# A change to a kernel

A Trainium2 kernel in raw Bass. Each change is traced through the code before it is run; then its result is given, and at the end why.

## The inputs

The reference program's inputs, by name, type and shape:

~~~text
x: float32 [4, 96, 256, 256]
L0_conv_Wv: float32 [96, 96]
L0_conv_bv: float32 [96]
L0_conv_Wqk: float32 [192, 96]
L0_conv_bqk: float32 [192]
L0_conv_Wm1: float32 [2, 256]
L0_conv_bm1: float32 [256]
L0_conv_Wm2: float32 [256, 3]
L0_conv_bm2: float32 [3]
L0_conv_Wdw: float32 [96, 1, 5, 5]
L0_conv_bdw: float32 [96]
L0_conv_Wp: float32 [96, 96]
L0_conv_bp: float32 [96]
L0_ffn_W1: float32 [384, 96]
L0_ffn_b1: float32 [384]
L0_ffn_W2: float32 [96, 384]
L0_ffn_b2: float32 [96]
~~~

## The kernel

This version passes the check below. Parts that the changes do not touch are left out, as marked.

~~~python
from contextlib import ExitStack
import concourse.bass as bass
from concourse import mybir
F32, BF16, F16, F8 = mybir.dt.float32, mybir.dt.bfloat16, mybir.dt.float16, mybir.dt.float8e5
ALU = mybir.AluOpType
ACT = mybir.ActivationFunctionType
AX_X = mybir.AxisListType.X
B, C, H, W = 4, 96, 256, 256
HEADS, HD, WS, SS = 3, 32, 8, 4
HID = 384
BAND = 32
PLAIN = H // BAND - 1
SCALE = HD ** -0.5
EPS_LN, EPS_TOK = 1e-6, 1e-5
TR, TC, OC = 4, 30, 26
# ... lines 16 to 20 left out
ROWS, ROWS_WRAP = 36, 40
UNITS, UNITS_WRAP = ROWS // 2, ROWS_WRAP // 2
NCH = BAND // 2
GC = 4
LAG = 5
UN = 16
STEPS = UN + LAG + 4
# ... lines 28 to 30 left out
VH = HD + 1
def build(nc, x, wqk, wv, wva, wp, bp, bdw, w1, b1, w2, b2, ident, shifts, wdw, rel, wm1, wm2, bm2, ones, masks, out):
    ctx = ExitStack()
    with ctx:
        def sb(name, shape, dt=F32):
            return ctx.enter_context(nc.sbuf_tensor(name, shape, dt))
        def sem(name):
            return ctx.enter_context(nc.semaphore(name))
        conv_m = sb("conv_m", [TIN, 2, C, TOUT])
        xh = sb("xh", [C + 1, ROWS_WRAP // TR, XW, TR])
        area_vz = sb("area_vz", [128, C * 100])
        work = sb("work", [128, 10032])
        wqk_s = sb("wqk_s", [C + 1, 2 * C])
        wv_s = sb("wv_s", [C + 1, TIN])
        wva_s = sb("wva_s", [C + 1, HEADS * VH])
        wp_s = sb("wp_s", [C, C])
        cols = sb("cols", [128, 16])
        w1_s = sb("w1_s", [C, HID], F16)
        w2_s = sb("w2_s", [128, 3, C], F8)
# ... lines 50 to 59 stand in the diff
        v_c = area_vz[0:TIN, :].rearrange("p (c r t) -> p c r t", c=C, r=10)
        z = area_vz[0:C, 0:BAND * W].rearrange("p (r w) -> p r w", w=W)
        used = [0]
        def cut(n, dt=F32):
            a = used[0]
            used[0] += n
# ... lines 66 to 84 stand in the diff
        assert used[0] <= 10032
        h8 = [h.rearrange("p t c -> p (t c)").bitcast(F8).rearrange("p (t c b) -> p t c b", t=4, b=2)[:, :, :, 1]
              for h in h16]
        xres = [area_vz[0:C, BAND * W + 512 * k:BAND * W + 512 * k + 512] for k in range(2)]
        hid = area_vz[:, 0:8192].rearrange("p (k n) -> p k n", k=2)
        used[0] = 0
        rel_s = cut(4096)[0:3, :]
        wm1_s = cut(256)[0:3, :]
        wm2_s = cut(8)[:, 0:6].rearrange("p (k h) -> p k h", k=2)
        shifts_s = cut(2 * TR * SHL)[0:25, :].rearrange("p (k n) -> p k n", k=2 * TR)
        wdw_s = cut(C)[0:25, :]
        w1_f = cut(HID)[0:C, :]
        w1_8 = cut(C, F8)[0:C, :]
# ... lines 98 to 104 stand in the diff
        s_arrived = sem("s_arrived")
# ... lines 106 to 114 stand in the diff
        s_ve = [sem(f"s_v_stored{k}") for k in range(3)]
        s_cv = [sem("s_conv_even"), sem("s_conv_odd")]
        s_ce = [sem("s_conv_stored_act"), sem("s_conv_stored_dve")]
# ... lines 118 to 133 stand in the diff
            "z16", "z8", "ffn2", "o16", "o16_biased", "out_ready"))
        s_st = [sem(f"s_stored{k}") for k in range(2)]
        counted = range(s_z_free.num, s_st[1].num + 1)
        block = ctx.enter_context(nc.Block())
        def over_bands(eng, body):
            with eng.Fori(0, B) as img:
                with eng.Fori(0, PLAIN) as sup:
                    body(img, sup, False)
                body(img, PLAIN, True)
# ... lines 143 to 146 left out
        def z_rows(c):
            return z[:, 2 * c:2 * c + 2, :].rearrange("p r w -> p (r w)")
        def chunks(n):
            return [c if 0 <= c < NCH else None for c in (n - LAG - d for d in range(5))]
# ... lines 151 to 154 left out
        def z_parts(wrap, bank, ro, c0, n, nt):
# ... lines 156 to 158 left out
            for a, b, m in ([(0, 0, 7), (8, 7, 1)] if wrap else [(0, 0, 8)]):
# ... lines 160 to 166 left out
                if nfull < nt:
                    at = OC * nfull + c0
                    yield rows[:, b:b + m, ro, at:at + n].rearrange("p r c -> p c r"), src[:, :, a:a + m, nfull]
        @block.sync
        def _(sp):
# ... lines 172 to 175 left out
            for dst, src in loads:
                sp.dma_start(dst if isinstance(dst, bass.AP) else dst[:], src).then_inc(s_weights, 16)
            sp.wait_ge(s_setup_done, 1)
            sp.sem_inc(s_z_free, 1)
            def rows_of(t, img, first, n=2):
                return t[img, :, bass.ds(first, n), :].rearrange("c r w -> c (r w)")
            def body(img, sup, wrap):
                if wrap:
                    units = [[(BAND * PLAIN + 2 + 2 * u, 2)] for u in range(15)] + \
                        [[(H - 2, 1), (H - 3, 1)], [(2, 1), (1, 1)], [(0, 2)], [(2, 2)], [(4, 2)]]
# ... lines 186 to 196 stand in the diff
                sp.sem_clear(s_arrived)
                for e in s_go.values():
                    sp.sem_inc(e, 1)
                def row_of(c):
                    return 2 * (c - NCH + 2) if wrap and c >= NCH - 2 else sup * BAND + SS + 2 * c
                for n in range(STEPS):
                    load, store = chunks(n + 1)[0], chunks(n)[4]
                    if load is not None:
                        if load >= 2:
                            sp.wait_ge(s_t, load - 1)
                        sp.dma_start(xres[load % 2], rows_of(x, img, row_of(load))).then_inc(s_xres[load % 2], 16)
                    if store is not None:
                        sp.wait_ge(s_ob, store + 1)
                        sp.dma_start(rows_of(out, img, row_of(store)), z_rows(store)).then_inc(s_st[store % 2], 16)
                for k in range(2):
                    sp.wait_ge(s_st[k], 16 * NCH // 2)
                sp.sem_inc(s_z_free, 1)
            over_bands(sp, body)
        @block.tensor
        def _(pe):
            mm, tp = nc.tensor.matmul, nc.tensor.transpose
# ... lines 218 to 231 left out
            for ab in range(2):
                for o in range(TOUT):
# ... lines 234 to 237 left out
                    ro, co = divmod(o, OC)
                    at = SH0 - (TR * co + ro)
                    last = mm(ps[0:TIN, 4 + grp % 2, C * (n % 4):C * (n % 4) + C],
                              shifts_s[:, TR * ab + ro, at:at + TIN], wdw_s, start=True, stop=True)
                    if n % 4 == 3:
                        last.then_inc(s_band, 1)
            pe.wait_ge(s_setup_done, 1)
# ... lines 245 to 270 stand in the diff
                for tr in range(ntr):
                    for part, (a, n) in enumerate(v_parts):
                        if tr >= 2:
                            pe.wait_ge(s_ve[part], tr - 1)
                        for t in range(n):
                            c0 = OC * (a + t)
                            last = mm(ps[0:TIN, [4, 6, 2][part] + tr % 2, TIN * t:TIN * t + TIN],
                                      xh[:, tr, c0:c0 + TC, :].rearrange("p c r -> p (c r)"), wv_s[:], start=True, stop=True)
                        last.then_inc(s_v[part], 1)
                for part in range(3):
                    pe.wait_ge(s_ve[part], ntr)
# ... lines 282 to 294 left out
                for i, (ro, c0, n, nt) in enumerate(pixel_groups(wrap)):
# ... lines 296 to 298 left out
                    for o in range(n):
                        last = tp(ps[0:C, 4 + 2 * e + (i // 2) % 2, m * o:m * o + m], conv_o[0:m, OC * ro + c0 + o, :],
                                  ident_s[0:m, 0:m])
                    last.then_inc(s_ct[e], 1)
                meet(pe, "pe")
                reader = {}
# ... lines 305 to 405 stand in the diff
            def copy(o, i, scale=1.0):
                return nc.scalar.activation(o, i, ACT.Copy, scale=scale)
# ... lines 408 to 411 left out
            act.wait_ge(s_setup_done, 1)
            def body(img, sup, wrap):
# ... lines 414 to 437 stand in the diff
                    for part in (0, 2):
                        a, n = v_parts[part]
                        act.wait_ge(s_v[part], tr + 1)
                        src = ps[0:TIN, [4, 6, 2][part] + tr % 2, 0:TIN * n].rearrange("p (t c) -> p c t", t=n)
                        copy(v_c[:, :, tr, a:a + n], src[:, 0:C, :]).then_inc(s_ve[part], 1)
                m = (ntr - 1) * NT
                for g in range(0, NCG, 2):
                    act.wait_ge(s_cv[0], g // 2 + 1)
                    copy(conv_o[0:m, :, GC * g:GC * g + GC],
                         ps[0:m, (g // 2) % 2, 0:GC * TOUT].rearrange("p (c o) -> p o c", c=GC)).then_inc(s_ce[0], 1)
                for i, (ro, c0, n, nt) in enumerate(pixel_groups(wrap)):
                    if i % 2 == 0:
                        act.wait_ge(s_ct[0], i // 2 + 1)
                        for dst, src in z_parts(wrap, 4 + (i // 2) % 2, ro, c0, n, nt):
# ... lines 452 to 503 stand in the diff
            v = nc.vector
            links = [0]
            def link(ins):
# ... lines 507 to 515 stand in the diff
            v.tensor_copy(bias8[0:C, 3:4], cols[0:C, 2:3], saturate=False)
            v.tensor_copy(w2_s[:], w2_f, saturate=False)
            link(v.tensor_copy(w1_8, w1_f, saturate=False))
            v.tensor_copy(w1_s[:], w1_8)
            v.tensor_copy(cols[:, 9:12], bias8[:, 0:3])
            v.tensor_copy(cols[0:C, 8:9], bias8[0:C, 3:4])
            dve.wait_ge(s_bias, 1)
            link(v.tensor_copy(table[:, 0, :, :], ps[:, 2, 0:192].rearrange("p (m h) -> p h m", h=HEADS)))
            for t in range(3):
                v.tensor_tensor(table[:, t + 1, :, :], table[:, 0, :, :],
                                masks_s[:, t:t + 1, :].broadcast_to([128, HEADS, 64]), ALU.add)
            for grp in range(2 * TOUT // 4):
                ab, o = divmod(4 * grp, TOUT)
                dve.wait_ge(s_band, grp + 1)
                v.tensor_copy(conv_m[:, ab, :, o:o + 4],
# ... lines 531 to 537 stand in the diff
                dve.wait_ge(link_sem, base + 1)
# ... lines 539 to 550 stand in the diff
                                           small[:, k, 7, t:t + 1], ALU.subtract, ALU.mult, **kind)
                last.then_inc(done, 1)
            def body(img, sup, wrap):
# ... lines 554 to 572 stand in the diff
                for tr in range(ntr):
                    dve.wait_ge(s_v[1], tr + 1)
# ... lines 575 to 581 left out
                for i, (ro, c0, n, nt) in enumerate(pixel_groups(wrap)):
                    if i % 2:
                        dve.wait_ge(s_ct[1], i // 2 + 1)
                        for dst, src in z_parts(wrap, 6 + (i // 2) % 2, ro, c0, n, nt):
                            last = v.tensor_scalar(dst, src, cols[0:C, 1:2], None, ALU.add)
# ... lines 587 to 614 stand in the diff
                        last = biased(0, 3 if g == 3 else 4, 2 if rows else 0)
                        if g == 3:
                            last = biased(3, 4, 3 if rows else 1)
# ... lines 618 to 657 stand in the diff
                                zz = z[:, 8 * r:8 * r + 8, c0_:c0_ + src.shape[-1]]
                            else:
                                zz = z[:, 8 * r:8 * r + 8, c0_:c0_ + 8 * nw].rearrange("p r (w c) -> p w r c", w=nw)
                            return v.tensor_tensor(zz, src, zz, ALU.add)
                        if g < 3:
                            last = add(64 * g + SS, 8, turned)
                        else:
                            add(64 * g + SS, 7, turned[:, 0:7, :, :])
                            add(W - SS, 1, turned[:, 7, :, 0:SS])
                            last = add(0, 1, turned[:, 7, :, SS:WS])
                        last.then_inc(s_za, 1)
                    if c4 is not None:
                        dve.wait_ge(s_o16, c4 + 1)
                        v.tensor_scalar(o16, o16, cols[0:C, 8:9], None, ALU.add).then_inc(s_o16b, 1)
            over_bands(dve, body)
        @block.gpsimd
        def _(pool):
# ... lines 675 to 681 stand in the diff
                                    (WRAP0, W - 10, 12), (WRAP0 + 12, 2, 4)]:
                    last = gp.tensor_copy(xh[0:C, 0:ng, dst:dst + n, :].rearrange("p g c r -> p g (c r)"),
# ... lines 684 to 686 left out
                meet(pool, "pool")
# ... lines 688 to 694 stand in the diff
                        pieces = [(0, 2, 2 * r, 2), (2, 4, 2 * r + 1, 0), (6, 2, 2 * r + 2, 0)]
                    dst = xw[n % 2].rearrange("p (w r c) -> p w r c", w=8, r=8)
                    for a, nr, rg, ri in pieces:
                        src = xh[:, rg, :, ri:ri + nr]
                        p0 = 2 + SS + 64 * g
                        nw = 6 if g == 3 else 8
                        last = gp.tensor_copy(dst[:, 0:nw, a:a + nr, :],
                                              src[:, p0:p0 + 8 * nw, :].rearrange("p (w c) r -> p w r c", w=nw))
                        if g == 3:
                            last = gp.tensor_copy(dst[:, 6:8, a:a + nr, :],
                                                  src[:, WRAP0:WRAP0 + 16, :].rearrange("p (w c) r -> p w r c", w=2))
                    last.then_inc(s_xw, 1)
                stage(0)
# ... lines 708 to 722 stand in the diff
                        gp.tensor_tensor(z_rows(c4), z_rows(c4), o16, ALU.add).then_inc(s_ob, 1)
                pool.sem_inc(s_psum_free, 1)
            over_bands(pool, body)
def _constants(np):
# ... lines 727 to 731 left out
    zone = np.zeros((H, W), np.float32)
# ... lines 733 to 740 left out
    last = H // WS - 1
# ... lines 742 to 782 left out
~~~

## The check

Each version is built for the chip and then run in the instruction-level simulator with its race detector on. The run must end, and the outputs must be finite and agree with the reference within bounds. A version can fail by a data race, a semaphore race, a deadlock, NaN or inf, wrong values, a read of memory that it has not written, or a refusal by the build. The simulator fills memory that was never written with NaN and refuses most reads of bytes that still belong to an earlier tile.

## Change 1, to the kernel above

~~~diff
--- before.py
+++ after.py
@@ -50,10 +50,11 @@
         ident_s = sb("ident_s", [128, 128])
         identh_s = sb("identh_s", [128, 128], F16)
         table = sb("table", [128, 4, HEADS, 64])
-        stats = sb("stats", [128, 4, 4, 6])
-        small = sb("small", [128, 4, 8, 4])
+        stats = sb("stats", [128, 5, 4, 6])
+        small = sb("small", [128, 5, 8, 4])
+        power = sb("power", [128, 4])
         rowmax = sb("rowmax", [128, 12])
-        rden = sb("rden", [128, 12])
+        rden = sb("rden", [128, 2, 6])
         bias8 = sb("bias8", [128, 4], F8)
         ones_s = sb("ones_s", [1, 64])
         bm2_s = sb("bm2_s", [1, HEADS])
@@ -66,19 +67,19 @@
             v = work[:, a:a + n]
             return v if dt == F32 else v.bitcast(dt)
         conv_o = work[0:9 * NT, 0:TOUT * C].rearrange("p (o c) -> p o c", c=C)
-        xin = [cut(512)[0:C, :] for _ in range(2)]
-        xn = [cut(384).rearrange("p (t c) -> p t c", t=4) for _ in range(2)]
+        xin = [cut(512)[0:C, :] for _ in range(3)]
+        xn = [cut(384).rearrange("p (t c) -> p t c", t=4) for _ in range(3)]
         used[0] = 0
         xw = [cut(512)[0:C + 1, :] for _ in range(2)]
         q_s = cut(512)[0:C, :]
         k_s = cut(512)[0:C, :]
         p_s = cut(768).rearrange("p (h j m) -> p h j m", h=HEADS, j=4)
-        pt_s = cut(1536)[0:64, :].rearrange("p (h j m) -> p h j m", h=HEADS, j=4)
-        v_s = [cut(8 * 99)[0:64, :].rearrange("p (w d) -> p w d", w=8) for _ in range(2)]
+        pt_s = cut(768).rearrange("p (i m) -> p i m", i=2 * HEADS)
+        v_s = [cut(4 * 99).rearrange("p (w d) -> p w d", w=4) for _ in range(2)]
         o_s = cut(384).rearrange("p (j c) -> p j c", j=4)
         h16 = [cut(192, F16).rearrange("p (t c) -> p t c", t=4) for _ in range(2)]
         ht = [cut(256, F16)[0:C, :] for _ in range(2)]
-        y16 = cut(768, F16).rearrange("p (j n) -> p j n", j=3)
+        y16 = [cut(768, F16).rearrange("p (j n) -> p j n", j=3) for _ in range(2)]
         z8 = [cut(384, F8).rearrange("p (j n) -> p j n", j=3) for _ in range(2)]
         o16 = cut(256, F16)[0:C, :]
         tq = [cut(512)[0:C, :] for _ in range(2)]
@@ -98,7 +99,7 @@
         w2_f = cut(3 * C).rearrange("p (j c) -> p j c", j=3)
         masks_s = cut(192).rearrange("p (k m) -> p k m", k=3)
         ps = ctx.enter_context(nc.psum_tensor("ps", [128, 8, 512], F32))
-        psh = ps[:, 7, 0:256].bitcast(F16)
+        psh = ps[:, 3, 0:256].bitcast(F16)
         s_weights, s_setup_link, s_setup_done = sem("s_weights"), sem("s_setup_link"), sem("s_setup_done")
         s_hid, s_hid_e, s_bias = sem("s_hidden"), sem("s_hidden_stored"), sem("s_bias")
         s_band, s_band_e = sem("s_banded"), sem("s_banded_stored")
@@ -106,9 +107,8 @@
         s_go = {e: sem(f"s_go_{e}") for e in ("pe", "act", "dve", "pool")}
         s_z_free = sem("s_z_free")
         s_psum_free = sem("s_psum_free")
-        s_xin = [sem(f"s_xin{k}") for k in range(2)]
-        s_xt, s_stat, s_std, s_xn, s_xna, s_back = (sem(f"s_{n}") for n in (
-            "x_turned", "x_statistics", "x_deviation", "x_normal", "x_normal_act", "x_turned_back"))
+        s_xin = [sem(f"s_xin{k}") for k in range(3)]
+        s_xt, s_stat, s_xn, s_xna, s_back = (sem(f"s_{n}") for n in ("x_turned", "x_statistics", "x_normal", "x_normal_act", "x_turned_back"))
         s_link, s_rl, s_nm = sem("s_statistics_link"), sem("s_x_rstd"), sem("s_x_minus_mean_rstd")
         s_xh, s_pad = sem("s_xh"), sem("s_pad")
         s_v = [sem(f"s_v{k}") for k in range(3)]
@@ -118,16 +118,16 @@
         s_ct = [sem("s_conv_turned_even"), sem("s_conv_turned_odd")]
         s_ze = [sem("s_z_stored_act"), sem("s_z_stored_dve")]
         s_h16z = sem("s_h16_zero")
-        s_xw, s_q, s_k, s_va, s_vb = sem("s_xw"), sem("s_q"), sem("s_k"), sem("s_va"), sem("s_vb")
-        s_qe, s_ke, s_vae, s_vbe = sem("s_q_stored"), sem("s_k_stored"), sem("s_va_stored"), sem("s_vb_stored")
+        s_xw, s_q, s_k, s_va = sem("s_xw"), sem("s_q"), sem("s_k"), sem("s_va")
+        s_qe, s_ke, s_vae = sem("s_q_stored"), sem("s_k_stored"), sem("s_va_stored")
         s_s, s_sb, s_mx, s_sub, s_p = (sem(f"s_{n}") for n in (
             "scores", "scores_biased", "rowmax", "scores_minus_max", "probs"))
         s_pt, s_pte = sem("s_probs_turned"), sem("s_probs_turned_stored")
         s_o, s_rden, s_oe, s_ot, s_za = (sem(f"s_{n}") for n in (
             "attended", "denominators", "attended_scaled", "attended_turned", "z_added"))
         s_xres = [sem(f"s_xres{k}") for k in range(2)]
-        s_pr, s_t, s_tc, s_tt, s_tst, s_tsd, s_tr, s_h8, s_hp, s_ht = (sem(f"s_{n}") for n in (
-            "projected", "t", "t_kept", "t_turned", "t_statistics", "t_deviation", "t_rstd", "h8", "h_turned", "h_stored"))
+        s_pr, s_t, s_tc, s_tt, s_tst, s_tr, s_h8, s_hp, s_ht = (sem(f"s_{n}") for n in (
+            "projected", "t", "t_kept", "t_turned", "t_statistics", "t_rstd", "h8", "h_turned", "h_stored"))
         s_tlink = sem("s_t_statistics_link")
         s_f1, s_y = sem("s_ffn1"), sem("s_y16")
         s_z16, s_z8, s_f2, s_o16, s_o16b, s_ob = (sem(f"s_{n}") for n in (
@@ -186,11 +186,11 @@
                 else:
                     units = [[(sup * BAND + 2 + 2 * u, 2)] for u in range(UNITS)]
                 for u, parts in enumerate(units):
-                    if u >= 2:
-                        sp.wait_ge(s_xt, u - 1)
+                    if u >= 3:
+                        sp.wait_ge(s_xt, u - 2)
                     at = 0
                     for first, n in parts:
-                        sp.dma_start(xin[u % 2][:, at * W:(at + n) * W], rows_of(x, img, first, n)).then_inc(s_xin[u % 2], 16)
+                        sp.dma_start(xin[u % 3][:, at * W:(at + n) * W], rows_of(x, img, first, n)).then_inc(s_xin[u % 3], 16)
                         at += n
                 sp.wait_ge(s_arrived, 4)
                 sp.sem_clear(counted)
@@ -245,26 +245,26 @@
             def body(img, sup, wrap):
                 nu = UNITS_WRAP if wrap else UNITS
                 pe.wait_ge(s_psum_free, 1)
-                came = [0, 0]
-                for u in range(nu + 1):
+                came = [0, 0, 0]
+                for u in range(nu + 2):
                     if u < nu:
-                        k = u % 2
+                        k = u % 3
                         came[k] += 32 if wrap and u in (15, 16) else 16
                         pe.wait_ge(s_xin[k], came[k])
-                        if u >= 2:
-                            pe.wait_ge(s_xn, u - 1)
-                            pe.wait_ge(s_xna, u - 1)
+                        if u >= 3:
+                            pe.wait_ge(s_xn, u - 2)
+                            pe.wait_ge(s_xna, u - 2)
                         for t in range(4):
-                            last = tp(ps[:, k + 4 * (t // 2), C * t:C * t + C], xin[k][:, 128 * t:128 * t + 128], ident_s[0:C, 0:C])
+                            last = tp(ps[:, k + 3 * (t // 2), C * t:C * t + C], xin[k][:, 128 * t:128 * t + 128], ident_s[0:C, 0:C])
                         last.then_inc(s_xt, 1)
-                    if u >= 1:
-                        k = (u - 1) % 2
-                        pe.wait_ge(s_xn, u)
-                        pe.wait_ge(s_xna, u)
-                        if u >= 3:
-                            pe.wait_ge(s_xh, u - 2)
+                    if u >= 2:
+                        i = u - 2
+                        pe.wait_ge(s_xn, i + 1)
+                        pe.wait_ge(s_xna, i + 1)
+                        if i >= 2:
+                            pe.wait_ge(s_xh, i - 1)
                         for t in range(4):
-                            last = tp(ps[0:C, 2 + k, 128 * t:128 * t + 128], xn[k][:, t, :], ident_s[:])
+                            last = tp(ps[0:C, 6 + i % 2, 128 * t:128 * t + 128], xn[i % 3][:, t, :], ident_s[:])
                         last.then_inc(s_back, 1)
                 pe.wait_ge(s_pad, 1)
                 ntr = (ROWS_WRAP if wrap else ROWS) // TR
@@ -305,101 +305,100 @@
                 def free(bank):
                     if bank in reader:
                         pe.wait_ge(*reader[bank])
-                pe.wait_ge(s_h16z, 1)
-                for n in range(STEPS):
-                    k, back = n % 2, n - 1 if 1 <= n <= UN else None
+                for n in range(-1, STEPS):
+                    back = n - 1 if 1 <= n <= UN else None
                     c0, c1, c2, c3, c4 = chunks(n)
-                    if n < UN:
-                        pe.wait_ge(s_xw, n + 1)
-                        free(3)
-                        mm(ps[0:C, 3, :], wqk_s[:, 0:C], xw[k], start=True, stop=True).then_inc(s_q, 1)
-                        reader[3] = s_qe, n + 1
-                        free(4)
-                        mm(ps[0:C, 4, :], wqk_s[:, C:2 * C], xw[k], start=True, stop=True).then_inc(s_k, 1)
-                        reader[4] = s_ke, n + 1
-                    if back is not None:
-                        pe.wait_ge(s_p, back + 1)
-                        for h in range(HEADS):
-                            free(5 + h)
-                            for j in range(4):
-                                last = tp(ps[0:64, 5 + h, 128 * j:128 * j + 128], p_s[:, h, j, :], ident_s[:])
-                            last.then_inc(s_pt, 1)
-                            reader[5 + h] = s_pte, 3 * back + h + 1
-                    if n < UN:
-                        free(3)
-                        for w in range(4):
-                            last = mm(ps[0:64, 3, 99 * w:99 * w + 99], xw[k][:, 64 * w:64 * w + 64], wva_s[:], start=True, stop=True)
-                        last.then_inc(s_va, 1)
-                        reader[3] = s_vae, n + 1
-                        free(4)
-                        for w in range(4):
-                            last = mm(ps[0:64, 4, 99 * w:99 * w + 99], xw[k][:, 64 * (w + 4):64 * (w + 4) + 64], wva_s[:],
-                                      start=True, stop=True)
-                        last.then_inc(s_vb, 1)
-                        reader[4] = s_vbe, n + 1
-                    if c0 is not None:
-                        pe.wait_ge(s_za, 4 * (c0 // 4) + 4)
-                        free(5)
-                        mm(ps[0:C, 5, :], wp_s[:], z_rows(c0), start=True, stop=True).then_inc(s_pr, 1)
-                        reader[5] = s_t, c0 + 1
-                    if c1 is not None:
-                        pe.wait_ge(s_t, c1 + 1)
-                        free(6)
-                        for t in range(4):
-                            last = tp(ps[:, 6, C * t:C * t + C], tq[c1 % 2][:, 128 * t:128 * t + 128], ident_s[0:C, 0:C])
-                        last.then_inc(s_tt, 1)
-                        reader[6] = s_h8, c1 + 1
-                    if n < UN:
+                    if 0 <= n < UN:
                         pe.wait_ge(s_qe, n + 1)
                         pe.wait_ge(s_ke, n + 1)
-                        if n >= 2:
-                            pe.wait_ge(s_sb, n - 1)
+                        free(2)
                         for w in range(8):
+                            half, j = (w // 2) % 2, 2 * (w // 4) + w % 2
                             for h in range(HEADS):
-                                at = 256 * k + 64 * (w // 2)
-                                last = mm(ps[64 * (w % 2):64 * (w % 2) + 64, h, at:at + 64],
+                                last = mm(ps[64 * half:64 * half + 64, h, 64 * j:64 * j + 64],
                                           q_s[32 * h:32 * h + 32, 64 * w:64 * w + 64],
                                           k_s[32 * h:32 * h + 32, 64 * w:64 * w + 64], start=True, stop=True)
                         last.then_inc(s_s, 1)
-                    if c2 is not None:
-                        pe.wait_ge(s_h8, c2 + 1)
-                        free(7)
-                        for t in range(4):
-                            last = tp(psh[0:C, 128 * t:128 * t + 128], h16[c2 % 2][:, t, :], identh_s[:])
-                        last.then_inc(s_hp, 1)
-                        reader[7] = s_ht, c2 + 1
-                    if back is not None:
-                        pe.wait_ge(s_vae, back + 1)
-                        pe.wait_ge(s_vbe, back + 1)
-                        pe.wait_ge(s_pte, 3 * back + 3)
-                        free(3)
-                        for h in range(HEADS):
-                            for w in range(8):
-                                half, j = w % 2, w // 2
-                                last = mm(ps[64 * half:64 * half + 64, 3, 99 * j + VH * h:99 * j + VH * h + VH],
-                                          pt_s[:, h, j, 64 * half:64 * half + 64], v_s[back % 2][:, w, VH * h:VH * h + VH],
-                                          start=True, stop=True)
-                        last.then_inc(s_o, 1)
-                        reader[3] = s_oe, back + 1
+                        reader[0] = reader[1] = reader[2] = s_sb, n + 1
                     if c3 is not None:
                         pe.wait_ge(s_ht, c3 + 1)
-                        for j, bank in enumerate((4, 5, 7)):
+                        for j, bank in enumerate((5, 3, 4)):
                             free(bank)
                             mm(ps[:, bank, :], w1_s[:, 128 * j:128 * j + 128], ht[c3 % 2], start=True, stop=True).then_inc(s_f1, 1)
                             reader[bank] = s_y, 3 * c3 + j + 1
                     if back is not None:
+                        pe.wait_ge(s_vae, back + 1)
+                        pe.wait_ge(s_pte, 2 * back + 2)
+                        free(7)
+                        free(5)
+                        for h in range(HEADS):
+                            for w in range(8):
+                                a, half, jp = w // 4, (w // 2) % 2, w % 2
+                                last = mm(ps[64 * half:64 * half + 64, 5 + 2 * jp, 99 * a + VH * h:99 * a + VH * h + VH],
+                                          pt_s[64 * jp:64 * jp + 64, 2 * h + a, 64 * half:64 * half + 64],
+                                          v_s[back % 2][64 * jp:64 * jp + 64, 2 * a + half, VH * h:VH * h + VH],
+                                          start=True, stop=True)
+                        last.then_inc(s_o, 1)
+                        reader[5] = reader[7] = s_oe, back + 1
+                    if c2 is not None:
+                        pe.wait_ge(s_h8, c2 + 1)
+                        free(3)
+                        if c2 == 0:
+                            pe.wait_ge(s_h16z, 1)
+                        for t in range(4):
+                            last = tp(psh[0:C, 128 * t:128 * t + 128], h16[c2 % 2][:, t, :], identh_s[:])
+                        last.then_inc(s_hp, 1)
+                        reader[3] = s_ht, c2 + 1
+                    if c0 is not None:
+                        pe.wait_ge(s_za, 4 * (c0 // 4) + 4)
+                        free(4)
+                        mm(ps[0:C, 4, :], wp_s[:], z_rows(c0), start=True, stop=True).then_inc(s_pr, 1)
+                        reader[4] = s_t, c0 + 1
+                    if n + 1 < UN:
+                        k = (n + 1) % 2
+                        pe.wait_ge(s_xw, n + 2)
+                        free(0)
+                        mm(ps[0:C, 0, :], wqk_s[:, 0:C], xw[k], start=True, stop=True).then_inc(s_q, 1)
+                        reader[0] = s_qe, n + 2
+                        free(1)
+                        mm(ps[0:C, 1, :], wqk_s[:, C:2 * C], xw[k], start=True, stop=True).then_inc(s_k, 1)
+                        reader[1] = s_ke, n + 2
+                        free(2)
+                        for i in range(4):
+                            last = mm(ps[:, 2, 99 * i:99 * i + 99], xw[k][:, 128 * i:128 * i + 128], wva_s[:], start=True, stop=True)
+                        last.then_inc(s_va, 1)
+                        reader[2] = s_vae, n + 2
+                    if back is not None:
                         pe.wait_ge(s_oe, back + 1)
+                        turned = ps[0:C, 7, :].rearrange("p (a b c q) -> p a b c q", a=2, b=2, c=2)
                         for j in range(4):
-                            last = tp(ps[0:C, 3, 128 * j:128 * j + 128], o_s[:, j, :], ident_s[:])
+                            last = tp(turned[:, j % 2, :, j // 2, :], o_s[:, j, :], ident_s[:])
                         last.then_inc(s_ot, 1)
-                        reader[3] = s_za, back + 1
+                        reader[7] = s_za, back + 1
                     if c4 is not None:
                         pe.wait_ge(s_z8, c4 + 1)
-                        free(4)
+                        free(5)
                         for j in range(3):
-                            last = mm(ps[0:C, 4, :], w2_s[:, j, :], z8[c4 % 2][:, j, :], start=(j == 0), stop=(j == 2))
+                            last = mm(ps[0:C, 5, :], w2_s[:, j, :], z8[c4 % 2][:, j, :], start=(j == 0), stop=(j == 2))
                         last.then_inc(s_f2, 1)
-                        reader[4] = s_o16, c4 + 1
+                        reader[5] = s_o16, c4 + 1
+                    if c0 is not None:
+                        pe.wait_ge(s_t, c0 + 1)
+                        free(6)
+                        for t in range(4):
+                            last = tp(ps[:, 6, C * t:C * t + C], tq[c0 % 2][:, 128 * t:128 * t + 128], ident_s[0:C, 0:C])
+                        last.then_inc(s_tt, 1)
+                        reader[6] = s_h8, c0 + 1
+                    if 0 <= n < UN:
+                        pe.wait_ge(s_p, n + 1)
+                        for part in range(2):
+                            free(3 + part)
+                            for i in range(3):
+                                h, a = divmod(3 * part + i, 2)
+                                last = tp(ps[:, 3 + part, 128 * i:128 * i + 128],
+                                          p_s[:, h, 2 * a:2 * a + 2, :].rearrange("p j m -> p (j m)"), ident_s[:])
+                            last.then_inc(s_pt, 1)
+                            reader[3 + part] = s_pte, 2 * n + part + 1
             over_bands(pe, body)
         @block.scalar
         def _(act):
@@ -414,24 +413,19 @@
                 nu = UNITS_WRAP if wrap else UNITS
                 for u in range(nu + 2):
                     if u < nu:
-                        k = u % 2
-                        act.wait_ge(s_stat, u + 1)
-                        nc.scalar.activation(small[:, k, 6, :], small[:, k, 5, :], ACT.Sqrt, bias=cols[:, 6:7],
-                                             scale=1.0 / C).then_inc(s_std, 1)
-                    if 1 <= u <= nu:
-                        k = (u - 1) % 2
-                        act.wait_ge(s_nm, u)
+                        k = u % 3
+                        act.wait_ge(s_nm, u + 1)
                         if u >= 3:
                             act.wait_ge(s_back, u - 2)
                         for t in range(2, 4):
-                            last = nc.scalar.activation(xn[k][:, t, :], ps[:, k + 4, C * t:C * t + C], ACT.Identity,
+                            last = nc.scalar.activation(xn[k][:, t, :], ps[:, k + 3, C * t:C * t + C], ACT.Identity,
                                                         bias=small[:, k, 1, t:t + 1], scale=small[:, k, 7, t:t + 1])
                         last.then_inc(s_xna, 1)
                     if u >= 2:
                         i = u - 2
                         act.wait_ge(s_back, i + 1)
                         copy(xh[0:C, i // 2, 2:2 + W, 2 * (i % 2):2 * (i % 2) + 2].rearrange("p w r -> p r w"),
-                             ps[0:C, 2 + i % 2, :].rearrange("p (r w) -> p r w", r=2)).then_inc(s_xh, 1)
+                             ps[0:C, 6 + i % 2, :].rearrange("p (r w) -> p r w", r=2)).then_inc(s_xh, 1)
                 act.wait_ge(s_z_free, 1)
                 ntr = (ROWS_WRAP if wrap else ROWS) // TR
                 for tr in range(ntr):
@@ -452,52 +446,49 @@
                             last = nc.scalar.activation(dst, src, ACT.Identity, bias=cols[0:C, 1:2])
                         last.then_inc(s_ze[0], 1)
                 meet(act, "act")
-                for n in range(STEPS):
+                for n in range(-1, STEPS):
                     back = n - 1 if 1 <= n <= UN else None
                     c0, c1, c2, c3, c4 = chunks(n)
-                    if n < UN:
-                        act.wait_ge(s_q, n + 1)
-                        if n >= 1:
-                            act.wait_ge(s_s, n)
-                        copy(q_s, ps[0:C, 3, :], SCALE).then_inc(s_qe, 1)
-                        act.wait_ge(s_k, n + 1)
-                        copy(k_s, ps[0:C, 4, :]).then_inc(s_ke, 1)
                     if back is not None:
                         if back >= 1:
                             act.wait_ge(s_o, back)
-                        for h in range(HEADS):
-                            act.wait_ge(s_pt, 3 * back + h + 1)
-                            copy(pt_s[:, h, :, :], ps[0:64, 5 + h, :].rearrange("p (j m) -> p j m", j=4)).then_inc(s_pte, 1)
-                    if n < UN:
-                        act.wait_ge(s_vb, n + 1)
-                        copy(v_s[n % 2][:, 4:8, :], ps[0:64, 4, 0:396].rearrange("p (w d) -> p w d", w=4)).then_inc(s_vbe, 1)
-                    if c0 is not None:
-                        act.wait_ge(s_t, c0 + 1)
-                        copy(z_rows(c0), tq[c0 % 2]).then_inc(s_tc, 1)
+                        for part in range(2):
+                            act.wait_ge(s_pt, 2 * back + part + 1)
+                            copy(pt_s[:, 3 * part:3 * part + 3, :],
+                                 ps[:, 3 + part, 0:384].rearrange("p (i m) -> p i m", i=3)).then_inc(s_pte, 1)
+                    if c3 is not None:
+                        if c3 >= 2:
+                            act.wait_ge(s_z8, c3 - 1)
+                        for j, bank in enumerate((5, 3, 4)):
+                            act.wait_ge(s_f1, 3 * c3 + j + 1)
+                            copy(y16[c3 % 2][:, j, :], ps[:, bank, :]).then_inc(s_y, 1)
                     if c2 is not None:
                         act.wait_ge(s_hp, c2 + 1)
                         if c2 >= 2:
                             act.wait_ge(s_f1, 3 * (c2 - 2) + 3)
                         copy(ht[c2 % 2], psh[0:C, :]).then_inc(s_ht, 1)
-                    if c1 is not None:
-                        k = 2 + c1 % 2
-                        act.wait_ge(s_tst, c1 + 1)
-                        nc.scalar.activation(small[:, k, 6, :], small[:, k, 5, :], ACT.Sqrt, bias=cols[:, 7:8],
-                                             scale=1.0 / C).then_inc(s_tsd, 1)
-                    if c3 is not None:
-                        if c3 >= 1:
-                            act.wait_ge(s_z8, c3)
-                        for j, bank in enumerate((4, 5, 7)):
-                            act.wait_ge(s_f1, 3 * c3 + j + 1)
-                            copy(y16[:, j, :], ps[:, bank, :]).then_inc(s_y, 1)
-                    if n < UN:
+                    if 0 <= n < UN:
                         act.wait_ge(s_sub, n + 1)
                         nc.scalar.activation(p_s, p_s, ACT.Exp).then_inc(s_p, 1)
+                    if n + 1 < UN:
+                        act.wait_ge(s_q, n + 2)
+                        if n >= 0:
+                            act.wait_ge(s_s, n + 1)
+                        copy(q_s, ps[0:C, 0, :], SCALE).then_inc(s_qe, 1)
+                        act.wait_ge(s_k, n + 2)
+                        copy(k_s, ps[0:C, 1, :]).then_inc(s_ke, 1)
+                        act.wait_ge(s_va, n + 2)
+                        if n >= 1:
+                            act.wait_ge(s_o, n)
+                        copy(v_s[(n + 1) % 2], ps[:, 2, 0:396].rearrange("p (w d) -> p w d", w=4)).then_inc(s_vae, 1)
+                    if c0 is not None:
+                        act.wait_ge(s_t, c0 + 1)
+                        copy(z_rows(c0), tq[c0 % 2]).then_inc(s_tc, 1)
                     if c4 is not None:
                         act.wait_ge(s_f2, c4 + 1)
                         if c4 >= 1:
                             act.wait_ge(s_ob, c4)
-                        copy(o16, ps[0:C, 4, :]).then_inc(s_o16, 1)
+                        copy(o16, ps[0:C, 5, :]).then_inc(s_o16, 1)
             over_bands(act, body)
         @block.vector
         def _(dve):
@@ -507,9 +498,8 @@
                 links[0] += 1
                 ins.then_inc(s_setup_link, 1)
                 dve.wait_ge(s_setup_link, links[0])
+            v.memset(power[:], -0.5)
             v.memset(xh[:], 1.0)
-            v.memset(cols[:, 6:7], EPS_LN)
-            v.memset(cols[:, 7:8], EPS_TOK)
             dve.wait_ge(s_weights, 16 * 19)
             v.tensor_copy(identh_s[:], ident_s[:])
             v.tensor_copy(bias8[:, 0:3], cols[:, 3:6], saturate=False)
@@ -531,7 +521,7 @@
                               ps[0:TIN, 4 + grp % 2, 0:4 * C].rearrange("p (o c) -> p c o", o=4)).then_inc(s_band_e, 1)
             dve.wait_ge(s_band_e, 2 * TOUT // 4)
             v.memset(small[:], 0.0).then_inc(s_setup_done, 1)
-            def statistics(banks, k, link_sem, base, done):
+            def statistics(banks, k, link_sem, base, eps, done):
                 for t in range(4):
                     last = v.bn_stats(stats[:, k, t, :], ps[:, banks[t // 2], C * t:C * t + C])
                 last.then_inc(link_sem, 1)
@@ -539,12 +529,12 @@
                 st, sm = stats[:, k, :, :], small[:, k, :, :]
                 v.tensor_tensor(sm[:, 0, :], st[:, :, 1], st[:, :, 4], ALU.add)
                 v.tensor_tensor(sm[:, 1, :], st[:, :, 1], st[:, :, 4], ALU.subtract)
-                v.tensor_tensor(sm[:, 2, :], st[:, :, 2], st[:, :, 5], ALU.add).then_inc(link_sem, 1)
+                v.scalar_tensor_tensor(sm[:, 2, :], st[:, :, 2], C * eps, st[:, :, 5], ALU.add, ALU.add).then_inc(link_sem, 1)
                 dve.wait_ge(link_sem, base + 2)
                 v.tensor_scalar(sm[:, 4, :], sm[:, 0, :], 0.5, None, ALU.mult)
-                v.tensor_tensor(sm[:, 3, :], sm[:, 1, :], sm[:, 1, :], ALU.mult).then_inc(link_sem, 1)
+                v.scalar_tensor_tensor(sm[:, 3, :], sm[:, 1, :], 0.25, sm[:, 1, :], ALU.mult, ALU.mult).then_inc(link_sem, 1)
                 dve.wait_ge(link_sem, base + 3)
-                v.scalar_tensor_tensor(sm[:, 5, :], sm[:, 3, :], C / 4, sm[:, 2, :], ALU.mult, ALU.add).then_inc(done, 1)
+                v.scalar_tensor_tensor(sm[:, 5, :], sm[:, 2, :], 1.0 / C, sm[:, 3, :], ALU.mult, ALU.add).then_inc(done, 1)
             def normalise(bank, k, o, tiles, done, **kind):
                 for t in range(tiles):
                     last = v.tensor_scalar(o[:, t, :], ps[:, bank, C * t:C * t + C], small[:, k, 4, t:t + 1],
@@ -554,19 +544,18 @@
                 nu = UNITS_WRAP if wrap else UNITS
                 for u in range(nu + 1):
                     if u < nu:
+                        k = u % 3
                         dve.wait_ge(s_xt, u + 1)
-                        if u >= 2:
-                            dve.wait_ge(s_xna, u - 1)
-                        statistics((u % 2, u % 2 + 4), u % 2, s_link, 3 * u, s_stat)
+                        if u >= 3:
+                            dve.wait_ge(s_xna, u - 2)
+                        statistics((k, k + 3), k, s_link, 3 * u, EPS_LN, s_stat)
                     if u >= 1:
-                        k = (u - 1) % 2
-                        dve.wait_ge(s_std, u)
-                        if u >= 3:
-                            dve.wait_ge(s_back, u - 2)
-                        v.reciprocal(small[:, k, 7, :], small[:, k, 6, :]).then_inc(s_rl, 1)
+                        k = (u - 1) % 3
                         dve.wait_ge(s_rl, u)
                         v.scalar_tensor_tensor(small[:, k, 1, :], small[:, k, 4, :], -1.0, small[:, k, 7, :],
                                                ALU.mult, ALU.mult).then_inc(s_nm, 1)
+                        if u >= 4:
+                            dve.wait_ge(s_back, u - 3)
                         normalise(k, k, xn[k], 2, s_xn)
                 dve.wait_ge(s_z_free, 1)
                 ntr = (ROWS_WRAP if wrap else ROWS) // TR
@@ -587,28 +576,18 @@
                         last.then_inc(s_ze[1], 1)
                 meet(dve, "dve")
                 for n in range(STEPS):
-                    k, back = n % 2, n - 1 if 1 <= n <= UN else None
+                    back = n - 1 if 1 <= n <= UN else None
                     c0, c1, c2, c3, c4 = chunks(n)
-                    if n < UN:
-                        if n >= 2:
-                            dve.wait_ge(s_o, n - 1)
-                        dve.wait_ge(s_va, n + 1)
-                        v.tensor_copy(v_s[k][:, 0:4, :], ps[0:64, 3, 0:396].rearrange("p (w d) -> p w d", w=4)).then_inc(s_vae, 1)
-                    if c0 is not None:
-                        dve.wait_ge(s_pr, c0 + 1)
-                        dve.wait_ge(s_xres[c0 % 2], 16 * (c0 // 2 + 1))
-                        if c0 >= 2:
-                            dve.wait_ge(s_tt, c0 - 1)
-                            dve.wait_ge(s_tc, c0 - 1)
-                        v.scalar_tensor_tensor(tq[c0 % 2], ps[0:C, 5, :], cols[0:C, 0:1], xres[c0 % 2],
-                                               ALU.add, ALU.add).then_inc(s_t, 1)
+                    if c1 is not None:
+                        dve.wait_ge(s_tt, c1 + 1)
+                        statistics((6, 6), 3 + c1 % 2, s_tlink, 3 * c1, EPS_TOK, s_tst)
                     if n < UN:
                         g = n % 4
                         rows = wrap and n // 4 == 3
                         dve.wait_ge(s_s, n + 1)
                         if n >= 1:
-                            dve.wait_ge(s_pt, 3 * n)
-                        scores = ps[:, 0:3, 256 * k:256 * k + 256].rearrange("p h (j m) -> p h j m", j=4)
+                            dve.wait_ge(s_pt, 2 * n)
+                        scores = ps[:, 0:3, 0:256].rearrange("p h (j m) -> p h j m", j=4)
                         def biased(j0, j1, t):
                             tab = table[:, t, :, :].unsqueeze(2).broadcast_to([128, HEADS, j1 - j0, 64])
                             return v.tensor_tensor(p_s[:, :, j0:j1, :], scores[:, :, j0:j1, :], tab, ALU.add)
@@ -618,40 +597,43 @@
                         last.then_inc(s_sb, 1)
                         dve.wait_ge(s_sb, n + 1)
                         v.reduce_max(rowmax[:], p_s.rearrange("p h j m -> p (h j) m"), AX_X).then_inc(s_mx, 1)
-                    if c1 is not None:
-                        dve.wait_ge(s_tt, c1 + 1)
-                        statistics((6, 6), 2 + c1 % 2, s_tlink, 3 * c1, s_tst)
                     if back is not None:
                         dve.wait_ge(s_o, back + 1)
                         if back >= 1:
                             dve.wait_ge(s_ot, back)
-                        att = ps[:, 3, 0:396].rearrange("p (q d) -> p q d", d=VH)
-                        v.reciprocal(rden[:], att[:, :, HD]).then_inc(s_rden, 1)
+                        att = ps[:, 5:8:2, 0:198].rearrange("p c (q d) -> p c q d", d=VH)
+                        v.reciprocal(rden[:], att[:, :, :, HD]).then_inc(s_rden, 1)
                         dve.wait_ge(s_rden, back + 1)
-                        v.tensor_tensor(o_s.rearrange("p j (h d) -> p (j h) d", h=HEADS), att[:, :, 0:HD],
-                                        rden[:].unsqueeze(2).broadcast_to([128, 12, HD]), ALU.mult).then_inc(s_oe, 1)
+                        v.tensor_tensor(o_s.rearrange("p (c a) (h d) -> p c (a h) d", c=2, h=HEADS), att[:, :, :, 0:HD],
+                                        rden[:].unsqueeze(3).broadcast_to([128, 2, 6, HD]), ALU.mult).then_inc(s_oe, 1)
+                    if c0 is not None:
+                        dve.wait_ge(s_pr, c0 + 1)
+                        dve.wait_ge(s_xres[c0 % 2], 16 * (c0 // 2 + 1))
+                        if c0 >= 2:
+                            dve.wait_ge(s_tt, c0 - 1)
+                            dve.wait_ge(s_tc, c0 - 1)
+                        v.scalar_tensor_tensor(tq[c0 % 2], ps[0:C, 4, :], cols[0:C, 0:1], xres[c0 % 2],
+                                               ALU.add, ALU.add).then_inc(s_t, 1)
                     if c1 is not None:
-                        kk = 2 + c1 % 2
-                        dve.wait_ge(s_tsd, c1 + 1)
+                        dve.wait_ge(s_tr, c1 + 1)
                         if c1 >= 2:
                             dve.wait_ge(s_hp, c1 - 1)
-                        v.reciprocal(small[:, kk, 7, :], small[:, kk, 6, :]).then_inc(s_tr, 1)
-                        dve.wait_ge(s_tr, c1 + 1)
                         if c1 == 0:
                             dve.wait_ge(s_h16z, 1)
-                        normalise(6, kk, h8[c1 % 2], 4, s_h8, saturate=False)
+                        normalise(6, 3 + c1 % 2, h8[c1 % 2], 4, s_h8, saturate=False)
                     if c3 is not None:
+                        y = y16[c3 % 2]
                         for j in range(3):
                             dve.wait_ge(s_y, 3 * c3 + j + 1)
-                            last = v.tensor_scalar(y16[:, j, :], y16[:, j, :], cols[:, 9 + j:10 + j], 0.0, ALU.add, ALU.max)
+                            last = v.tensor_scalar(y[:, j, :], y[:, j, :], cols[:, 9 + j:10 + j], 0.0, ALU.add, ALU.max)
                         last.then_inc(s_z16, 1)
                         dve.wait_ge(s_z16, c3 + 1)
                         if c3 >= 2:
                             dve.wait_ge(s_f2, c3 - 1)
-                        v.tensor_copy(z8[c3 % 2], y16, saturate=False).then_inc(s_z8, 1)
+                        v.tensor_copy(z8[c3 % 2], y, saturate=False).then_inc(s_z8, 1)
                     if back is not None:
                         dve.wait_ge(s_ot, back + 1)
-                        turned = ps[0:C, 3, :].rearrange("p (w r c) -> p w r c", w=8, r=8)
+                        turned = ps[0:C, 7, :].rearrange("p (w r c) -> p w r c", w=8, r=8)
                         r, g = divmod(back, 4)
                         def add(c0_, nw, src):
                             if nw == 1:
@@ -675,7 +657,12 @@
             gp = nc.gpsimd
             pool.wait_ge(s_setup_done, 1)
             pool.sem_inc(s_psum_free, 1)
+            def rstd(k):
+                return gp.tensor_tensor(small[:, k, 7, :], small[:, k, 5, :], power[:], ALU.pow)
             def body(img, sup, wrap):
+                for u in range(UNITS_WRAP if wrap else UNITS):
+                    pool.wait_ge(s_stat, u + 1)
+                    rstd(u % 3).then_inc(s_rl, 1)
                 ng = (ROWS_WRAP if wrap else ROWS) // TR
                 pool.wait_ge(s_xh, 2 * ng)
                 for dst, src, n in [(0, 4, 1), (1, 3, 1), (W + 2, W, 1), (W + 3, W - 1, 1),
@@ -688,7 +675,7 @@
                 def stage(n):
                     r, g = divmod(n, 4)
                     if n >= 2:
-                        pool.wait_ge(s_vb, n - 1)
+                        pool.wait_ge(s_va, n - 1)
                     if wrap and r == 3:
                         pieces = [(0, 2, 6, 2), (2, 2, 7, 0), (4, 2, 8, 2), (6, 2, 9, 0)]
                     else:
@@ -708,15 +695,19 @@
                 for kk in range(2):
                     last = gp.memset(h16[kk], 0.0)
                 last.then_inc(s_h16z, 1)
+                stage(1)
                 for n in range(STEPS):
-                    c4 = chunks(n)[4]
-                    if n + 1 < UN:
-                        stage(n + 1)
+                    c1, c4 = chunks(n)[1], chunks(n)[4]
+                    if c1 is not None:
+                        pool.wait_ge(s_tst, c1 + 1)
+                        rstd(3 + c1 % 2).then_inc(s_tr, 1)
                     if n < UN:
                         pool.wait_ge(s_mx, n + 1)
                         pp = p_s.rearrange("p h j m -> p (h j) m")
                         gp.tensor_tensor(pp, pp, rowmax[:].unsqueeze(2).broadcast_to([128, 12, 64]),
                                          ALU.subtract).then_inc(s_sub, 1)
+                    if n + 2 < UN:
+                        stage(n + 2)
                     if c4 is not None:
                         pool.wait_ge(s_o16b, c4 + 1)
                         pool.wait_ge(s_tc, c4 + 1)
~~~

### Trace

1. Hunks in order.
- Buffers: `stats` and `small` get 5 slots, `power` [128,4] is new, `rden` becomes [128,2,6].
- `work`: `xin`/`xn` go to three slots, `pt_s` and `v_s` to 128 partitions, `y16` is doubled. `psh` moves to bank 3.
- Semaphores: `s_std`, `s_tsd`, `s_vb`, `s_vbe` go; `s_xin` gets a third.
- sync: `xin[u % 3]`.
- tensor phase A: turned x in banks k and k+3, turned back in 6/7. Phase C: loop from -1, new bank plan.
- scalar: Sqrt removed, order changed, all of V copied here.
- vector: variance formula, reordering, `att` over banks 5 and 7.
- gpsimd: `rstd` by `pow`, `stage` runs two ahead.

2. Space. Phase C cuts: 1024+1024+768+768+792+384+384+512+1536+768+256+1024 = 9240 words, against the assert at 10032. Phase A takes 3*512+3*384 = 2688. Outside `work`, growth is 96+128+16 = 240 bytes per partition. `XW` is unprinted; with about 276 the total is near 211,050 bytes, against about 212,800 usable. It fits on that estimate; the exact sum cannot be formed.

3. Variance. Old: sqrt((d²·C/4 + M)/C + eps), then reciprocal. New: row 2 = M + C·eps, row 3 = 0.25·d², row 5 = row2/C + row3, then power -0.5. These are equal. Row 2 is published at link base+2 and row 3 at base+3; both are waited on. `power` is set by `v.memset(power[:], -0.5)` ahead of `s_setup_done` on the same engine, and Pool waits for that. Operands are [128,4] fp32 in SBUF, so no PSUM on Pool. The Trainium skill does not say whether Pool takes `pow`; it remains a small build risk.

4. Phase A, by hand. u=0,1,2 use banks (0,3), (1,4), (2,5); u=3 reuses (0,3) after `s_xn`≥1 and `s_xna`≥1. Turning back i=0,1 uses 6,7, and i=2 waits for `s_xh`≥1. `xin[0]` is reloaded at u=3 after `s_xt`≥1. In wrap bodies, units 15 and 16 add 32 on slots 0 and 1, as `came` does. `xn[0]` is rewritten for unit 3: the vector engine at u=4 waits for `s_back`≥1, and the scalar engine at u=3 also for 1. Slot 0 of `small` is rewritten at u=3 after `s_xna`≥1.

5. Can phase A lock? Normalising u-1 needs Pool's `s_rl`≥u, which needs `s_stat`≥u from the preceding vector trip. PE at u needs `xna` u-2, from scalar trip u-3. Scalar trip u needs `s_nm` u+1, from vector trip u+1, which needs PE trip u+1, which needs scalar trip u-2. All point backwards. Last trip: u=nu+1 on PE turns back unit nu-1, and the scalar loop ends there too.

6. Hand-over to V. PE waits for `s_pad`, which follows `s_xh` ≥ 2*ng, so banks 6/7 are drained; banks 0 to 5 are closed by the last `s_xn`/`s_xna` waits. The counted semaphores are cleared at the meeting, after Pool has used every `s_stat`.

7. Phase C, start. n=-1: q, k, va of unit 0 into banks 0, 1, 2, after `s_xw`≥1. n=0: scores wait for `s_qe` 1, `s_ke` 1 and `free(2)`=`s_vae` 1, then write 0,1,2. q of unit 1 waits for `free(0)`=`s_sb` 1. `xw[1]` comes from the prelude `stage(1)`. Pool's `stage(2)` waits for `s_va` 1, the last read of `xw[0]`; matmuls complete in order, so q and k have read too.

8. Window mapping. w = 4a+2·half+jp. Scores go to partition half, j=2a+jp. Window 7 lands at half 1, j 3, as before; half 0 of j 3 is now window 5 instead of 6. Neither crosses the column edge, so `biased(3, 4, ...)` with unchanged masks stays right. Transposing `p_s[:, h, 2a:2a+2]` puts jp·64+m on partitions and half·64+q on columns at i=2h+a. V for window w is at partition half jp, index w//2 = 2a+half. The attended matmul reads exactly these.

9. Row tiles in one bank? The Trainium skill's PSUM page says two row tiles writing one bank × quadrant together collide. Attended uses K rows 64·jp with bank 5+2·jp, so each bank gets one row tile. Scores give each 32-row h its own bank. Later writers of 5 and 7 wait for `s_oe`.

10. Output side. `att` is c=2, q=(a h)=6, d=33 over columns 0:198. `o_s` index 2c+a, with strides 96 and 32, merges to (a h). The turned view takes a=j%2, c=j//2, with b=half free: column block 4a+2b+c = w. Every 64-column block of bank 7 is written before `turned` is read. The output has two free dims of 2×64 fp32; whether the transpose builder takes that shape is not printed, though its count is 128.

11. Middle trip n=10: c0=5, c1=4, c2=3, c3=2, c4=1, back=9.
- Bank 5: ffn1 j0 after `s_o16` 1; attended after `s_y` 7; ffn2 after `s_oe` 10.
- Bank 3: ffn1 j1 after `s_pte` 19; `psh` after `s_y` 8; probabilities after `s_ht` 4.
- Bank 4: ffn1 j2 after `s_pte` 20; projection after `s_y` 9; probabilities after `s_t` 6.
- Bank 6: t turned after `s_h8` 5. Bank 7: attended after `s_za` 9.
Each pair is closed by its reader.

12. Circular wait in that trip? ACT: pt copies, y, ht, exp, then q/k/v. PE: scores, ffn1, attended, h turn, projection, qkv. The vector engine biases after `s_s` 11 without needing qkv, Pool subtracts, exp follows. ACT's v copy waits for `s_o` 10, already issued ahead of qkv. PE waits for `s_oe` 10, reached after `s_o` 10. `s_t` 6 precedes normalise, which frees bank 6 with `s_h8` 5 before PE's turn. Pool waits for `s_tst` 5, issued before the bias. No cycle.

13. Reuse of SBUF. `y16[c3%2]` is rewritten after `s_z8` c3-1. `z8` after `s_f2` c3-1. `v_s[(n+1)%2]` after `s_o` n. `pt_s` after `s_o` back. `p_s` after `s_pt` 2n. `h16` after `s_hp` c1-1. The moved `s_h16z` wait stands at c2==0, and the vector engine waits at c1==0. `o16` keeps `s_ob`.

14. Ends. Last unit 15: probabilities turned at n=15, attended at n=16, `s_za` 16 at n=16; chunk 12 at n=17 needs 16. Chunk 15 leaves at n=24=STEPS-1. The final `s_psum_free` follows `s_ob` 16. The next body's loads follow every output store.

15. Weighing. No race, cycle or wrong mapping was found. The riskiest access is attended into banks 5 and 7, closed by `free(7)`, `free(5)` and the 5+2·jp split. What remains is build acceptance: `pow` on Pool, the split transpose output, the `5:8:2` slice. The forecast is a pass.

Verdict before the run: it passes the check (chance of passing: 84 in 100).

### Result

The version passed the check.

## Why change 1 passed

A near version failed with a data race:

~~~text
PsumBankConflict: PSUM bank conflict (core 0): PE WRITE(ps) and the earlier PE WRITE(ps) both use PSUM bank 0, partitions 0-31, and nothing orders them: the earlier instruction is PE instruction #1145 and engine PE is only synchronized with PE instructions through #1140. PSUM collision: two Tensor Engine matmuls from different row tiles (stationary operands at SBUF partitions 0 and 32, tiling mode 32x64) write the same PSUM bank quadrant (partitions 0-63 and 0-63) without ordering. The PE array runs different row tiles of one tiling mode concurrently; on trn2 this is NRT error 1004 (PSUM_COLLISION) at 4 or more fp32 columns per matmul and silently wrong sums at 1-2 columns.
[cut]
~~~

From that version to this one (the hunks that bear on the fault; 6 others are left out):

~~~diff
--- before.py
+++ after.py
@@ -55,5 +55,5 @@
         power = sb("power", [128, 4])
         rowmax = sb("rowmax", [128, 12])
-        rden = sb("rden", [128, 12])
+        rden = sb("rden", [128, 2, 6])
         bias8 = sb("bias8", [128, 4], F8)
         ones_s = sb("ones_s", [1, 64])
@@ -312,22 +312,36 @@
                         pe.wait_ge(s_qe, n + 1)
                         pe.wait_ge(s_ke, n + 1)
-                        free(0)
+                        free(2)
                         for w in range(8):
                             half, j = (w // 2) % 2, 2 * (w // 4) + w % 2
                             for h in range(HEADS):
-                                last = mm(ps[64 * half:64 * half + 64, h // 2, 256 * (h % 2) + 64 * j:256 * (h % 2) + 64 * j + 64],
+                                last = mm(ps[64 * half:64 * half + 64, h, 64 * j:64 * j + 64],
                                           q_s[32 * h:32 * h + 32, 64 * w:64 * w + 64],
                                           k_s[32 * h:32 * h + 32, 64 * w:64 * w + 64], start=True, stop=True)
                         last.then_inc(s_s, 1)
-                        reader[0] = s_sb, n + 1
+                        reader[0] = reader[1] = reader[2] = s_sb, n + 1
                     if c3 is not None:
                         pe.wait_ge(s_ht, c3 + 1)
-                        for j, bank in enumerate((4, 2, 3)):
+                        for j, bank in enumerate((5, 3, 4)):
                             free(bank)
                             mm(ps[:, bank, :], w1_s[:, 128 * j:128 * j + 128], ht[c3 % 2], start=True, stop=True).then_inc(s_f1, 1)
                             reader[bank] = s_y, 3 * c3 + j + 1
+                    if back is not None:
+                        pe.wait_ge(s_vae, back + 1)
+                        pe.wait_ge(s_pte, 2 * back + 2)
+                        free(7)
+                        free(5)
+                        for h in range(HEADS):
+                            for w in range(8):
+                                a, half, jp = w // 4, (w // 2) % 2, w % 2
+                                last = mm(ps[64 * half:64 * half + 64, 5 + 2 * jp, 99 * a + VH * h:99 * a + VH * h + VH],
+                                          pt_s[64 * jp:64 * jp + 64, 2 * h + a, 64 * half:64 * half + 64],
+                                          v_s[back % 2][64 * jp:64 * jp + 64, 2 * a + half, VH * h:VH * h + VH],
+                                          start=True, stop=True)
+                        last.then_inc(s_o, 1)
+                        reader[5] = reader[7] = s_oe, back + 1
                     if c2 is not None:
                         pe.wait_ge(s_h8, c2 + 1)
-                        free(5)
+                        free(3)
                         if c2 == 0:
                             pe.wait_ge(s_h16z, 1)
@@ -335,19 +349,5 @@
                             last = tp(psh[0:C, 128 * t:128 * t + 128], h16[c2 % 2][:, t, :], identh_s[:])
                         last.then_inc(s_hp, 1)
-                        reader[5] = s_ht, c2 + 1
-                    if back is not None:
-                        pe.wait_ge(s_vae, back + 1)
-                        pe.wait_ge(s_pte, 2 * back + 2)
-                        free(7)
-                        for h in range(HEADS):
-                            for w in range(8):
-                                a, half, jp = w // 4, (w // 2) % 2, w % 2
-                                j = 2 * a + jp
-                                last = mm(ps[64 * half:64 * half + 64, 7, 99 * j + VH * h:99 * j + VH * h + VH],
-                                          pt_s[64 * jp:64 * jp + 64, 2 * h + a, 64 * half:64 * half + 64],
-                                          v_s[back % 2][64 * jp:64 * jp + 64, 2 * a + half, VH * h:VH * h + VH],
-                                          start=True, stop=True)
-                        last.then_inc(s_o, 1)
-                        reader[7] = s_oe, back + 1
+                        reader[3] = s_ht, c2 + 1
                     if c0 is not None:
                         pe.wait_ge(s_za, 4 * (c0 // 4) + 4)
@@ -588,6 +588,5 @@
                         if n >= 1:
                             dve.wait_ge(s_pt, 2 * n)
-                        scores = ps[:, 0:2, :].rearrange("p b n -> p (b n)")[:, 0:768].rearrange(
-                            "p (h j m) -> p h j m", h=HEADS, j=4)
+                        scores = ps[:, 0:3, 0:256].rearrange("p h (j m) -> p h j m", j=4)
                         def biased(j0, j1, t):
                             tab = table[:, t, :, :].unsqueeze(2).broadcast_to([128, HEADS, j1 - j0, 64])
@@ -603,9 +602,9 @@
                         if back >= 1:
                             dve.wait_ge(s_ot, back)
-                        att = ps[:, 7, 0:396].rearrange("p (q d) -> p q d", d=VH)
-                        v.reciprocal(rden[:], att[:, :, HD]).then_inc(s_rden, 1)
+                        att = ps[:, 5:8:2, 0:198].rearrange("p c (q d) -> p c q d", d=VH)
+                        v.reciprocal(rden[:], att[:, :, :, HD]).then_inc(s_rden, 1)
                         dve.wait_ge(s_rden, back + 1)
-                        v.tensor_tensor(o_s.rearrange("p j (h d) -> p (j h) d", h=HEADS), att[:, :, 0:HD],
-                                        rden[:].unsqueeze(2).broadcast_to([128, 12, HD]), ALU.mult).then_inc(s_oe, 1)
+                        v.tensor_tensor(o_s.rearrange("p (c a) (h d) -> p c (a h) d", c=2, h=HEADS), att[:, :, :, 0:HD],
+                                        rden[:].unsqueeze(3).broadcast_to([128, 2, 6, HD]), ALU.mult).then_inc(s_oe, 1)
                     if c0 is not None:
                         dve.wait_ge(s_pr, c0 + 1)
~~~

The easiest place to break was the PE's small row tiles. A head's scores contract over 32 partitions, `q_s[32 * h:32 * h + 32, ...]`, so the three heads are three row tiles, and the PE runs different row tiles concurrently. The PSUM page and the message give the rule: two row tiles of one tiling mode must not write one bank and quadrant unordered.

This version writes `ps[64 * half:64 * half + 64, h, 64 * j:64 * j + 64]`, one bank per head. The near version wrote bank `h // 2`, so h=0 (row 0) and h=1 (row 32) shared bank 0, at columns 0 and 256 onward. The message reports stationary operands at partitions 0 and 32, mode 32x64, bank 0; the pair is likely these two heads. Different columns do not help.

The change also makes attended contract over `64 * jp`, two row tiles. Here `5 + 2 * jp` gives each its own bank, with `free(7)` and `free(5)` in front. The near version put both in bank 7; that second collision was not reached (not run). The kernel before the change was protected by `pt_s` and `v_s` both starting at partition 0. The vector reads follow the new places: `ps[:, 0:3, 0:256]` and `ps[:, 5:8:2, 0:198]`. The simulator pass does not prove a chip run.

The trace in hindsight. The forecast was right. Step 9 decided it: it applied the row-tile rule to both the scores and the attended product. Step 14 is false in "The final `s_psum_free` follows `s_ob` 16": Pool has no wait on `s_ob`, and `pool.sem_inc(s_psum_free, 1)` is only issued after that add. What it is known to follow is the wait on `s_o16b` 16. The result settles the builder doubts of steps 3 and 10 (`pow` on Pool, the split transpose output) and the fit in step 2, which guessed `XW`. Step 6 rested on the unprinted body of `meet`.

To carry over. When a change packs matmuls with fewer than 128 contraction rows into PSUM, list each one's stationary start partition, its bank and its output partitions: different row tiles of one tiling mode must not write one bank and quadrant without an ordering between them, even at disjoint columns.
